# A change to a kernel

A Trainium2 kernel in raw Bass. Each change is traced through the code before it is run; then its result is given, and at the end why.

## The inputs

From the reference program:

~~~python
kernel_name = 'mk_gnn_preln_d2_gnn_r8_7c22e3'
_drawn_inputs = setup_inputs
def setup_inputs(seed: int=0):
    np.random.seed(seed)
    _w = jnp.asarray
    def _rec_inputs():
        import jax
        import jax.numpy as jnp
        _gk = jax.random.key(seed)
        x = -6.415e-05 + 1 * jax.random.normal(jax.random.fold_in(_gk, 1), (6250, 512), jnp.float32)
        _s = jax.random.randint(jax.random.fold_in(_gk, 2), (50000,), 0, 6250, jnp.int32)
        _d = jax.random.randint(jax.random.fold_in(_gk, 3), (50000,), 0, 6250, jnp.int32)
        _loop = jnp.arange(6250, dtype=jnp.int32)
        src = jnp.concatenate([_s, _d, _loop])
        dst = jnp.concatenate([_d, _s, _loop])
        _o = jnp.argsort(dst, stable=True)
        src = src[_o]
        dst = dst[_o]
        edge_weight = jax.random.uniform(jax.random.fold_in(_gk, 13), (106250,), jnp.float32, 0.0, 0.999994)
        return (x, src, dst, edge_weight)
    x, src, dst, edge_weight = _rec_inputs()
    def _L0_gnn_setup():
        import jax, jax.numpy as jnp
        import numpy as np
        N_NODES = 2500
        N_EDGES = 20000
        N_IN = 512
        N_OUT = 512
        key = jax.random.key(seed)
        k1, k2, k3, k4, k5 = jax.random.split(key, 5)
        x = jax.random.normal(k1, (N_NODES, N_IN), dtype=jnp.float32)
        vals = jax.random.uniform(k2, (N_EDGES,), dtype=jnp.float32)
        bound = 1.0 / np.sqrt(N_IN)
        weight = jax.random.uniform(k3, (N_OUT, N_IN), minval=-bound, maxval=bound, dtype=jnp.float32)
        row = jax.random.randint(k4, (N_EDGES,), 0, N_NODES, dtype=jnp.int32)
        col = jax.random.randint(k5, (N_EDGES,), 0, N_NODES, dtype=jnp.int32)
        return {'x': x, 'vals': vals, 'weight': weight, 'row': row, 'col': col}
    _L0_gnn_all = _L0_gnn_setup()
    _L0_gnn_in = {k: v for k, v in _L0_gnn_all.items() if k in ('weight',)}
    del _L0_gnn_all
    def _L1_gnn_setup():
        import jax, jax.numpy as jnp
        import numpy as np
        N_NODES = 6250
        D_IN = 512
        D_OUT = 512
        N_EDGES = 50000
        key = jax.random.key(seed)
        k1, k2, k3, k4 = jax.random.split(key, 4)
        features = jax.random.normal(k1, (N_NODES, D_IN), dtype=jnp.float32)
        limit = float(np.sqrt(6.0 / (D_IN + D_OUT)))
        weight = jax.random.uniform(k2, (D_IN, D_OUT), dtype=jnp.float32, minval=-limit, maxval=limit)
        edge_index = jax.random.randint(k3, (2, N_EDGES), 0, N_NODES, dtype=jnp.int64)
        edge_vals = jax.random.uniform(k4, (N_EDGES,), dtype=jnp.float32)
        return {'features': features, 'weight': weight, 'edge_vals': edge_vals, 'edge_index': edge_index}
    _L1_gnn_all = _L1_gnn_setup()
    _L1_gnn_in = {k: v for k, v in _L1_gnn_all.items() if k in ('weight',)}
    del _L1_gnn_all
    return {'x': x, 'src': src, 'dst': dst, 'edge_weight': edge_weight, 'L0_gnn_weight': _L0_gnn_in['weight'], 'L1_gnn_weight': _L1_gnn_in['weight']}
def setup_inputs(seed=0):
    import zlib
    import numpy as np
    out = dict(_drawn_inputs(seed))
    spreads = {}
    factors = {}
    for name, (base, spread) in spreads.items():
        noise = np.random.default_rng([zlib.crc32(name.encode()), seed]).standard_normal(out[name].shape)
        drawn = base * np.exp(spread * noise) if base else spread * noise
        out[name] = jnp.asarray(drawn.astype(out[name].dtype))
    for name, factor in factors.items():
        out[name] = (out[name] * factor).astype(out[name].dtype)
    return out
~~~

## The kernel

This version passes the check below. Parts that the changes do not touch are left out, as marked.

~~~python
from contextlib import ExitStack
import concourse.bass as bass
from concourse import mybir
from concourse.alu_op_type import AluOpType as ALU
F32 = mybir.dt.float32
F16 = mybir.dt.float16
I32 = mybir.dt.int32
ACT = mybir.ActivationFunctionType
AX = mybir.AxisListType
DVE = mybir.EngineType.DVE
P = 128
NODES = 6250
D = 512
KB = D // P
EDGES = 106250
EPS = 1e-5
TILES = -(-NODES // P)
LAST = NODES - (TILES - 1) * P
EP = 125
EC = EDGES // EP
BC = 50
BLOCKS = EC // BC
GC = 10
GROUPS = BC // GC
BT = 3
SLOT_GROUP = (0, 2, 3)
UNIT_LOG = 2
UNIT = 1 << UNIT_LOG
REC = 2
UCOLS = -(-(-(-(EP * BC) // UNIT) + TILES) // P)
COLS = UCOLS * UNIT
BLOCK_UNITS = UCOLS * P
CHUNK_UNITS_LOG = 7 - UNIT_LOG
CHUNK_UNITS = 1 << CHUNK_UNITS_LOG
MAX_UNITS = (EDGES + (UNIT - 1) * BLOCKS * TILES) // UNIT
U = 12
H = U // 2
CHUNKS = -(-((MAX_UNITS + TILES * (CHUNK_UNITS - 1)) // CHUNK_UNITS) // U) * U
PASSES = CHUNKS // U
SPAN = 18
USE_AT = 11
PART_AT = (3, 5, 8, 10)
BODY = 2 * SPAN
BODIES = CHUNKS // BODY - 1
SPREAD_CHUNKS = BODIES * BODY + U
TCHUNKS = -(-CHUNKS // P) * P
SPILL = CHUNKS * CHUNK_UNITS
OH = BC * TILES
ZW = OH // 2
ZR = 5
UROW = UNIT * REC
TABLE_ROWS = 3 * ZW * P // UROW
TW = TILES + 1
MASKS = 6
assert BT * (BLOCKS - 1) == TILES - 1 and EP * EC == EDGES and BLOCKS * BC == EC and GROUPS * GC == BC
assert BODY % U == 0 and 3 * H == SPAN and 2 * BODIES + 1 == TILES and SPREAD_CHUNKS <= CHUNKS
assert OH % 2 == 0 and ZW % ZR == 0 and SPILL + BLOCKS * BLOCK_UNITS <= TABLE_ROWS
assert EP * BC + TILES * (UNIT - 1) <= BLOCK_UNITS * UNIT and TCHUNKS * CHUNK_UNITS <= TABLE_ROWS
def build_gnn(nc, x, src, dst, edge_weight, w0, w1, out):
    with ExitStack() as ctx:
        def sb(name, shape, dt):
            return ctx.enter_context(nc.sbuf_tensor(name, shape, dt))
        def bcast(ap, axis, n):
            shape = list(ap.shape)
            shape.insert(axis, n)
            return ap.unsqueeze(axis).to_broadcast(shape)
        def sem(name):
            return ctx.enter_context(nc.semaphore(name))
        table = nc.dram_tensor("sorted_units", [TABLE_ROWS, UROW], F32).ap()
        support = [nc.dram_tensor(f"support{n}", [NODES, D], F32).ap() for n in range(2)]
        x1_dram = nc.dram_tensor("x1", [NODES, D], F32).ap()
        chunk_tile_dram = nc.dram_tensor("chunk_tile", [1, TCHUNKS], I32).ap()
        acc = sb("acc", [P, TILES * D], F32)
        onehot = acc[0:EP, 0:BLOCKS * OH // 2].bitcast(F16)
        row_ring = sb("row_ring", [P, U * D], F32)
        rows = [row_ring[:, j * D:(j + 1) * D] for j in range(U)]
        carved = [0]
        def carve(partitions, shape, dt):
            size = 1
            for n in shape:
                size *= n
            at, carved[0] = carved[0], carved[0] + size
            assert carved[0] <= U * D
            ap = row_ring[0:partitions, at:at + size]
            if dt != F32:
                ap = ap.bitcast(dt)
            if len(shape) == 2:
                ap = ap.rearrange("p (a b) -> p a b", a=shape[0])
            if len(shape) == 3:
                ap = ap.rearrange("p (a b c) -> p a b c", a=shape[0], b=shape[1])
            return ap
        work = sb("work", [P, 2 * GC * (P + COLS + REC * COLS)], F32)
        unit_mask = [work[:, u * BLOCKS * TILES:(u + 1) * BLOCKS * TILES].rearrange("p (b t) -> p b t", b=BLOCKS)
                     for u in range(MASKS)]
        sel = work[:, 0:U * P].rearrange("p (j m) -> p j m", j=U)
        perm_row = [work[0:EP, h * GC * P:(h + 1) * GC * P].rearrange("p (k m) -> p k m", k=GC)
                    for h in range(2)]
# ... lines 98 to 154 left out
        spill = sb("spill", [P, BLOCKS], F32)
        before = sb("before", [EP, EP], F16)
        pick = sb("pick", [EP, 2 * P - 1], F16)
        col_before = sb("col_before", [P, BC], F16)
# ... lines 159 to 171 left out
        bank = [ctx.enter_context(nc.psum_tensor(f"bank{i}", [P, D], F32)) for i in range(8)]
# ... lines 173 to 225 left out
        class Layer:
            def __init__(self, n):
                self.n = n
                self.index_staged = sem(f"index_staged{n}")
                self.gathered = [sem(f"gathered{n}_{j}") for j in range(U)]
                self.sel_ready = sem(f"sel_ready{n}")
                self.summed = sem(f"summed{n}")
                self.added = sem(f"added{n}")
        dense = [Dense(0), Dense(1)]
# ... lines 235 to 239 left out
        FILLS = 12
        CONSTANTS = 16
        def wait_alone(eng, signal, value):
            if isinstance(value, int):
                eng.wait_ge(signal, value)
            else:
                value = eng.to_reg(value)
                eng.wait_ge(filled, FILLS)
                eng.wait_ge(signal, value)
# ... lines 249 to 264 left out
        def spans(eng, body):
            body(0)
            body(1)
            with eng.Fori(2, BODIES) as it:
                body(it)
        def rows_of(t):
            return LAST if isinstance(t, int) and t == TILES - 1 else P
        def tile_rows(dram, t, n):
            if isinstance(t, int):
                return dram[t * P:t * P + n, :]
            return dram[bass.ds(t * P, n), :]
        def tile_acc(t, n):
            if isinstance(t, int):
                return acc[0:n, t * D:(t + 1) * D]
            return acc[0:n, bass.ds(t * D, D)]
        @block.sync
        def _(sp):
# ... lines 282 to 290 left out
            def load_tiles(d, source, ring):
                def load(t, j, n):
                    if not isinstance(t, int) or t >= ring:
                        wait_alone(sp, d.hid_ready, t - (ring - 1))
                        if d.n == 1:
                            wait_alone(sp, d.x1_stored[j], (t - j) * 4)
                    sp.dma_start(xin[j][0:n, :], tile_rows(source, t, n)).then_inc(d.x_loaded[j], 16)
                return load
            def store_x1(t, j, n):
                d = dense[1]
                wait_alone(sp, d.x1_ready, t + 1)
                sp.dma_start(tile_rows(x1_dram, t, n), xin[j][0:n, :]).then_inc(d.x1_stored[j], 16)
# ... lines 303 to 320 left out
            def spread():
                d = dense[1]
                def tiles_in_turn(load, store):
                    load(0, 0, 0)
                    load(1, 1, 0)
                    with sp.Fori(0, BODIES - 1) as it:
                        for j in range(2):
                            store(it * 2 + j, j)
                            load(it * 2 + (j + 2), j, it + 1)
                    store(TILES - 3, 0)
                    load(TILES - 1, 0, BODIES)
                    store(TILES - 2, 1)
                    store(TILES - 1, 0)
                def load_x(t, j, uses):
                    if not isinstance(uses, int) or uses:
                        wait_alone(sp, d.hid_ready, t - 1)
                        wait_alone(sp, d.x1_stored[j], uses * 16)
                    sp.dma_start(xin[j][0:rows_of(t), :], tile_rows(x, t, rows_of(t))).then_inc(d.x_loaded[j], 16)
                def store_x1(t, j):
                    wait_alone(sp, d.x1_ready, t + 1)
                    sp.dma_start(tile_rows(x1_dram, t, rows_of(t)), xin[j][0:rows_of(t), :])\
                        .then_inc(d.x1_stored[j], 16)
                tiles_in_turn(load_x, store_x1)
                sp.wait_ge(d.hid_ready, TILES)
                for j in range(2):
                    sp.wait_ge(d.x1_stored[j], 16 * (BODIES + 1 - j))
                def load_x1(t, j, uses):
                    if not isinstance(uses, int) or uses:
                        wait_alone(sp, fin_stored[j], uses * 16)
                    sp.dma_start(xin[j][0:rows_of(t), :], tile_rows(x1_dram, t, rows_of(t)))\
                        .then_inc(fin_loaded[j], 16)
                def store_out(t, j):
                    wait_alone(sp, fin_ready, t + 1)
                    sp.dma_start(tile_rows(out, t, rows_of(t)), xin[j][0:rows_of(t), :]).then_inc(fin_stored[j], 16)
                tiles_in_turn(load_x1, store_out)
                for j in range(2):
                    sp.wait_ge(fin_stored[j], 16 * (BODIES + 1 - j))
            def general():
                load = load_tiles(dense[1], x, 4)
                def load_and_store(t, j, n):
                    load(t, j, n)
                    store_x1(t, j, n)
                load(0, 0, P)
                load(1, 1, P)
                def step(t, j):
                    load(t + 2, (j + 2) % 4, P)
                    store_x1(t, j, P)
                for t in range(4):
                    step(t, t)
                with sp.Fori(1, TILES // 4 - 1) as it:
                    for j in range(4):
                        step(it * 4 + j, j)
                for t in range(TILES - 5, TILES - 3):
                    step(t, t % 4)
                load(TILES - 1, 0, LAST)
                for t in range(TILES - 3, TILES - 1):
                    store_x1(t, t % 4, P)
                store_x1(TILES - 1, 0, LAST)
                sp.wait_ge(dense[1].hid_ready, TILES)
                for j in range(4):
                    sp.wait_ge(dense[1].x1_stored[j], 16 * ((TILES - 1 - j) // 4 + 1))
                def load_x1(t, j, n):
                    if not isinstance(t, int) or t >= 4:
                        wait_alone(sp, fin_stored[j], (t - j) * 4)
                    sp.dma_start(xin[j][0:n, :], tile_rows(x1_dram, t, n)).then_inc(fin_loaded[j], 16)
                tiles_of(load_x1)(sp)
            two_forms(sp, spread, general)
        @block.gpsimd
        def _(pool):
            g = nc.gpsimd
            for buf, value in ((before, 1.0), (pick, 0.0), (col_before, 1.0), (ones16, 1.0), (tile_before, 1.0),
                               (tile_after_neg, -1.0), (tile_chunks, float(CHUNK_UNITS)), (tile_same, 0.0),
                               (ident, 0.0), (zeros, 0.0), (eps, EPS)):
# ... lines 394 to 400 left out
            g.iota(spill[:], pattern=[[BLOCK_UNITS, BLOCKS]], base=SPILL, channel_multiplier=0,
                   allow_small_or_imprecise_dtypes=True).then_inc(constants, 1)
            g.iota(chunk_limit[:], pattern=[[SPAN, TILES]], base=SPAN + USE_AT + 1, channel_multiplier=0,
                   allow_small_or_imprecise_dtypes=True).then_inc(constants, 1)
            pool.wait_ge(filled, FILLS)
            for buf in (before, tile_before, tile_after_neg, tile_chunks, col_before):
                g.affine_select(out=buf[:], in_=buf[:], compare_op=ALU.is_ge, fill=0.0, base=-1,
                                pattern=[[1, buf.shape[1]]], channel_multiplier=-1).then_inc(constants, 1)
            for buf in (tile_same, ident):
                g.affine_select(out=buf[:], in_=buf[:], compare_op=ALU.not_equal, fill=1.0, base=0,
                                pattern=[[1, buf.shape[1]]], channel_multiplier=-1).then_inc(constants, 1)
            g.affine_select(out=pick[:], in_=pick[:], compare_op=ALU.not_equal, fill=1.0, base=-(P - 1),
                            pattern=[[1, 2 * P - 1]], channel_multiplier=0).then_inc(constants, 1)
            pool.wait_ge(constants, 12)
            g.memset(col_before[64:65, :], float(UNIT)).then_inc(constants, 1)
            g.memset(chunk_limit[:, TILES - 1:TILES], float(SPREAD_CHUNKS)).then_inc(constants, 1)
            g.memset(tile_after_neg[:, TILES:TW], 0.0).then_inc(constants, 1)
            g.memset(tile_chunks[:, TILES:TW], 0.0).then_inc(constants, 1)
            pool.wait_ge(constants, CONSTANTS)
            def scatter(b, h):
                wait_alone(pool, units_out, b * 2 + 2)
                for u in range(UCOLS):
                    g.indirect_dma_start(
                        table, bass.IndirectOffsetOnAxis(ap=dest_now[h][:, u:u + 1], axis=0),
                        unit_out[h][:, u * UNIT:(u + 1) * UNIT, :].rearrange("p r v -> p (r v)"), None).then_inc(scattered[h], 16)
            def zero_onehot(b):
                wait_alone(pool, ranked_done, b * GROUPS + GROUPS)
                if isinstance(b, int):
                    g.tensor_copy(acc[:, b * ZW:(b + 1) * ZW].rearrange("p (z w) -> p z w", z=ZR), zeros_wide).then_inc(onehot_zeroed, 1)
                else:
                    g.tensor_copy(acc[:, bass.ds(b * ZW, ZW)].rearrange("p (z w) -> p z w", z=ZR), zeros_wide).then_inc(onehot_zeroed, 1)
            pool.wait_ge(table_zeroed, 48)
            g.memset(acc[:, BLOCKS * ZW:TILES * D], 0.0).then_inc(onehot_zeroed, 1)
            with pool.Fori(0, BLOCKS // 2) as it:
                for h in range(2):
                    zero_onehot(it * 2 + h)
                    scatter(it * 2 + h, h)
            zero_onehot(BLOCKS - 1)
            scatter(BLOCKS - 1, 0)
            def gather_loop(ly, passes):
                def gather(j):
                    g.indirect_dma_start(rows[j][:], None, support[ly.n],
                                         bass.IndirectOffsetOnAxis(ap=staged_index[:, j:j + 1], axis=0))\
                        .then_inc(ly.gathered[j], 16)
                for j in range(2):
                    pool.wait_ge(dense[ly.n].sup_stored[j], 16 * ((TILES - j + 1) // 2))
                for h in range(2):
                    pool.wait_ge(ly.index_staged, h + 1)
                    for j in range(h * H, h * H + H):
                        gather(j)
                with pool.Fori(1, passes) as it:
                    for h in range(2):
                        wait_alone(pool, ly.index_staged, it * 2 + (h + 1))
                        for j in range(h * H, h * H + H):
                            gather(j)
            def zero_acc(t, j, n):
                wait_alone(pool, dense[1].x1_ready, t + 1)
                g.tensor_copy(tile_acc(t, P).rearrange("p (z w) -> p z w", z=KB), bcast(zeros[:, 0:P], 1, KB)).then_inc(acc_zeroed, 1)
            def spread():
                gather_loop(layer[0], SPREAD_CHUNKS // U)
                gather_loop(layer[1], SPREAD_CHUNKS // U)
            def general():
                gather_loop(layer[0], PASSES)
                tiles_of(zero_acc)(pool)
                gather_loop(layer[1], PASSES)
            two_forms(pool, spread, general)
        @block.tensor
        def _(pe):
            mm = nc.tensor.matmul
            pe.wait_ge(constants, CONSTANTS)
            def count_block(b, bank_no, slot):
                pe.wait_ge(onehot_ready, b + 1)
                cols = bank[bank_no][:, bass.ds(slot * TW, TILES)]
                oh = onehot[:, bass.ds(b * OH, OH)].rearrange("p (k t) -> p k t", k=BC)
                for k in range(BC):
                    last = mm(cols, pick[:, P - 1 - k:2 * P - 1 - k], oh[:, k, :], start=(k == 0), stop=(k == BC - 1))
                last.then_inc(counted, 1)
            with pe.Fori(0, 10) as b:
                count_block(b, 0, b)
            with pe.Fori(10, BLOCKS) as b:
                count_block(b, 1, b - 10)
            pe.wait_ge(col_count_ready, 2)
            for b in range(BLOCKS):
                mm(bank[2][0:TILES, b:b + 1], col_count[:, b, 0:TILES], ones16[:], start=True, stop=True)\
                    .then_inc(tile_counts, 1)
            pe.wait_ge(unit_steps, 7)
            for b in range(BLOCKS):
                o = (b % 10) * TW
                mm(bank[3 + b // 10][:, o:o + TW], units_f[:, b:b + 1].to_broadcast([TILES, P]), tile_before[:],
                   start=True, stop=True).then_inc(starts_ready, 1)
            for b in range(BLOCKS):
                o = (b % 10) * TW
                at = bank[5 + b // 10][:, o:o + TW]
                mm(at, units_f[:, b:b + 1].to_broadcast([TILES, P]), tile_after_neg[:], start=True, stop=False)
# ... lines 495 to 510 left out
            def turn_tile(d, t, j, n):
                pe.wait_ge(d.hid_ready, t + 1)
                if not isinstance(t, int) or t >= 2:
                    pe.wait_ge(d.hidt_ready, t - 1)
                for q in range(KB):
                    last = nc.tensor.transpose(bank[j % 2][:, q * P:q * P + n], hid[j % 2][0:n, q * P:(q + 1) * P],
                                               ident[0:n, 0:n])
                last.then_inc(d.turned, 1)
            def product_part(d, t, j, n, q):
                if q == 0:
                    pe.wait_ge(d.hidt_ready, t + 1)
                    if not isinstance(t, int) or t >= 2:
                        pe.wait_ge(d.sup_ready, t - 1)
                part = mm(bank[2 + j % 2][0:n, :], hidt[j % 2][:, q * P:q * P + n], wt[d.n][:, q, :],
                          start=(q == 0), stop=(q == KB - 1))
                if q == KB - 1:
                    part.then_inc(d.product, 1)
            def product(d, t, j, n):
                for q in range(KB):
                    product_part(d, t, j, n, q)
            def dense_phase(d):
                turn_tile(d, 0, 0, P)
                def step(t, j):
                    turn_tile(d, t + 1, (j + 1) % 4, P)
                    product(d, t, j, P)
                for t in range(4):
                    step(t, t)
                with pe.Fori(1, TILES // 4 - 1) as it:
                    for j in range(4):
                        step(it * 4 + j, j)
                for t in range(TILES - 5, TILES - 2):
                    step(t, t % 4)
                turn_tile(d, TILES - 1, 0, LAST)
                product(d, TILES - 2, 3, P)
                product(d, TILES - 1, 0, LAST)
            def rank(b, h, gr):
# ... lines 547 to 550 left out
                at = bank[4 + no]
                mm(at[0:EP, 0:GC * TILES], before[:], onehot[:, bass.ds(group * GC * TILES, GC * TILES)],
                   start=True, stop=False)
                for i in range(GC):
# ... lines 555 to 559 left out
            def permute(b, h, gr):
                if gr == 0 and (not isinstance(b, int) or b >= 2):
                    pe.wait_ge(units_out, b * 2 - 2)
                no = (GROUPS * h + gr) % 2
                pe.wait_ge(perm_ready, b * GROUPS + (gr + 1))
                for i in range(GC):
                    last = mm(bank[6 + h][:, 0:REC * COLS], perm_row[no][:, i, :],
                              perm_val[no][:, i, :, :].rearrange("p v c -> p (v c)"),
                              start=(gr == 0 and i == 0), stop=(gr == GROUPS - 1 and i == GC - 1))
                last.then_inc(permuted, 1)
            def slot(t, j2):
                if not isinstance(t, int) or t < TILES:
                    turn_tile(dense[0], t, j2, P if not isinstance(t, int) or t < TILES - 1 else LAST)
                if not isinstance(t, int) or t >= 1:
                    product(dense[0], t - 1, 1 - j2, LAST if isinstance(t, int) and t == TILES else P)
            def sort_step(b, h, first=False, last=False):
                for gr in range(GROUPS):
                    if gr < GROUPS - 1 and not last:
                        rank(b, h, gr + 1)
                    if gr == GROUPS - 1 and not last and not (isinstance(b, int) and b == BLOCKS - 1):
                        rank(b + 1, 1 - h, 0)
                    for i in range(BT):
                        if SLOT_GROUP[i] == gr and not last and not (isinstance(b, int) and b * BT + i > TILES):
                            slot(b * BT + i, (h + i) % 2)
                    if not first:
                        permute(b - 1, 1 - h, gr)
            rank(0, 0, 0)
            sort_step(0, 0, first=True)
            sort_step(1, 1)
            with pe.Fori(1, BLOCKS // 2 - 1) as it:
                sort_step(it * 2, 0)
                sort_step(it * 2 + 1, 1)
            sort_step(BLOCKS - 3, 0)
            sort_step(BLOCKS - 2, 1)
            sort_step(BLOCKS - 1, 0)
            sort_step(BLOCKS, 1, last=True)
            pe.wait_ge(rows_loaded, 16 * (TCHUNKS // P))
            for half in range(TCHUNKS // P // 4):
                for v in range(REC):
                    for i in range(4):
                        rec = chunk_rows[4 * half + i].rearrange("c (m v) -> c v m", v=REC)[:, v, :]
                        last = nc.tensor.transpose(bank[2 * half + v][:, i * P:(i + 1) * P], rec, ident[:])
                    last.then_inc(rows_turned, 1)
            def chunk(ly, c, j, uses):
                pe.wait_ge(ly.sel_ready, c + 1)
                pe.wait_ge(ly.gathered[j], uses * 16 + 16)
                if not isinstance(c, int) or c >= 4:
                    pe.wait_ge(ly.added, c - 3)
                mm(bank[4 + j % 4][:], sel[:, j, :], rows[j][:], start=True, stop=True).then_inc(ly.summed, 1)
            def spread():
                def layer_spread(ly, d):
                    def body(it):
                        for k in range(2):
                            t = it * 2 + (k - 2)
                            dense_too = d is not None and (not isinstance(it, int) or t >= 0)
                            if dense_too:
                                turn_tile(d, t, k, P)
                            for i in range(SPAN):
                                at = k * SPAN + i
                                chunk(ly, it * BODY + at, at % U, it * (BODY // U) + at // U)
                                if dense_too and i in PART_AT:
                                    product_part(d, t, k, P, PART_AT.index(i))
                    spans(pe, body)
                    if d is not None:
                        turn_tile(d, TILES - 3, 0, P)
                    for j in range(U):
                        chunk(ly, BODIES * BODY + j, j, BODIES * (BODY // U))
                        if d is not None and j in PART_AT:
                            product_part(d, TILES - 3, 0, P, PART_AT.index(j))
                    if d is not None:
                        turn_tile(d, TILES - 2, 1, P)
                        turn_tile(d, TILES - 1, 0, LAST)
                        product(d, TILES - 2, 1, P)
                        product(d, TILES - 1, 0, LAST)
                layer_spread(layer[0], dense[1])
                layer_spread(layer[1], None)
            def general():
                def layer_loop(ly):
                    for j in range(U):
                        chunk(ly, j, j, 0)
                    with pe.Fori(1, PASSES) as it:
                        for j in range(U):
                            chunk(ly, it * U + j, j, it)
                layer_loop(layer[0])
                dense_phase(dense[1])
                layer_loop(layer[1])
            two_forms(pe, spread, general)
        @block.vector
        def _(dve):
            v = nc.vector
            dve.wait_ge(edges_loaded, 48)
            v.tensor_scalar(edge_loc[:], edge_src[:], P - 1, None, ALU.bitwise_and).then_inc(prep, 1)
            dve.wait_ge(prep, 1)
            v.scalar_tensor_tensor(out=edge_dst[:], in0=edge_dst[:], scalar=7, in1=edge_loc[:],
                                   op0=ALU.logical_shift_left, op1=ALU.bitwise_or).then_inc(prep, 1)
            dve.wait_ge(prep, 2)
            v.tensor_scalar(edge_loc[:], edge_src[:], 7, None, ALU.logical_shift_right).then_inc(prep, 1)
            dve.wait_ge(prep, 3)
            v.tensor_copy(edge_tile, edge_loc[:]).then_inc(prep, 1)
            v.tensor_copy(edge_pack, edge_dst[:]).then_inc(prep, 1)
            dve.wait_ge(prep, 5)
            dve.wait_ge(constants, CONSTANTS)
            with dve.Fori(0, BLOCKS) as b:
                v.tensor_tensor(onehot[:, bass.ds(b * OH, OH)].rearrange("p (k t) -> p k t", k=BC),
                                bcast(edge_tile[:, bass.ds(b * BC, BC)], 2, TILES),
                                bcast(iota[0:EP, 0:TILES], 1, BC), ALU.is_equal).then_inc(onehot_ready, 1)
            dve.wait_ge(tile_counts, BLOCKS)
            steps = iter(range(1, 100))
            def counted_step(ins):
                n = next(steps)
                ins.then_inc(unit_steps, 1)
                dve.wait_ge(unit_steps, n)
            counted_step(v.tensor_scalar(units_i[:], bank[2][0:TILES, 0:BLOCKS], float(UNIT - 1), None, ALU.add))
            counted_step(v.tensor_scalar(units_i[:], units_i[:], UNIT_LOG, None, ALU.logical_shift_right))
            counted_step(v.tensor_copy(units_f[:], units_i[:]))
            counted_step(v.tensor_tensor_scan(units_to[:], units_f[:], zeros[0:TILES, 0:BLOCKS], 0.0,
                                              ALU.add, ALU.add))
            v.tensor_scalar(chunks_i[:], units_to[:, BLOCKS - 1:BLOCKS], float(CHUNK_UNITS - 1), None, ALU.add)\
                .then_inc(unit_steps, 1)
            next(steps)
            counted_step(v.tensor_tensor(units_before[:], units_to[:], units_f[:], ALU.subtract))
            v.tensor_scalar(chunks_i[:], chunks_i[:], CHUNK_UNITS_LOG, None, ALU.logical_shift_right).then_inc(prep, 1)
            dve.wait_ge(prep, 6)
            counted_step(v.tensor_copy(chunks_f[:], chunks_i[:]))
            dve.wait_ge(starts_copied, 6)
            def dest_step(n, ins):
                ins.then_inc(dest_steps, 1)
                dve.wait_ge(dest_steps, n)
            uid = bcast(unit_id[:], 1, BLOCKS)
            dest_step(1, v.tensor_tensor(shift_step[:], unit_shift[:, :, 1:TW], unit_shift[:, :, 0:TILES],
                                         ALU.subtract))
            for first in range(0, UCOLS, MASKS):
                some = range(first, min(first + MASKS, UCOLS))
                if first:
                    dve.wait_ge(unit_dest_done, first)
                for u in some:
                    v.scalar_tensor_tensor(out=unit_mask[u - first], in0=unit_start[:, :, 1:TW],
                                           scalar=unit_id[:, u:u + 1], in1=shift_step[:],
                                           op0=ALU.is_le, op1=ALU.mult).then_inc(unit_masked, 1)
                for u in some:
                    dve.wait_ge(unit_masked, u + 1)
                    v.tensor_reduce(unit_dest[:, :, u], unit_mask[u - first], AX.X, ALU.add)\
                        .then_inc(unit_dest_done, 1)
            dve.wait_ge(unit_dest_done, UCOLS)
# ... lines 704 to 708 left out
            dest_step(5, v.tensor_reduce(chunk_tile_f[:], chunk_mask[:, :, 0:TILES - 1], AX.X, ALU.add))
            dest_step(6, v.tensor_scalar(chunk_tile_i[:], chunk_tile_f[:], float(D), None, ALU.mult))
            v.tensor_tensor(tile_late[:], chunk_start[0:1, :], chunk_limit[:], ALU.is_gt).then_inc(late_steps, 1)
            dve.wait_ge(late_steps, 1)
# ... lines 713 to 724 left out
            def scales(d, t, j, n):
                dve.wait_ge(d.std_ready, t + 1)
                v.reciprocal(rstd[0:n, j, :], std[0:n, j, :]).then_inc(d.rstd_ready, 1)
                dve.wait_ge(d.rstd_ready, t + 1)
                v.tensor_scalar(nmr[0:n, j, :], mv[0:n, j, 0:1], rstd[0:n, j, :], -1.0, ALU.mult, ALU.mult)\
                    .then_inc(d.norm_ready, 1)
            def copy_turned(d, t, j, n):
                dve.wait_ge(d.turned, t + 1)
                if not isinstance(t, int) or t >= 2:
                    dve.wait_ge(d.product, t - 1)
                v.tensor_copy(hidt[j % 2][:].rearrange("p (q m) -> p q m", q=KB)[:, :, 0:n],
                              bank[j % 2][:].rearrange("p (q m) -> p q m", q=KB)[:, :, 0:n])\
                    .then_inc(d.hidt_ready, 1)
            def dense_phase(d):
                def norm(t, j, n, use):
                    statistics(d, t, j, n, use)
                    scales(d, t, j, n)
                def step(t, j, it):
                    norm(t + 1, (j + 1) % 4, P, it + (j + 1) // 4)
                    copy_turned(d, t, j, P)
                norm(0, 0, P, 0)
                for t in range(4):
                    step(t, t, 0)
                with dve.Fori(1, TILES // 4 - 1) as it:
                    for j in range(4):
                        step(it * 4 + j, j, it)
                for t in range(TILES - 5, TILES - 2):
                    step(t, t % 4, t // 4)
                norm(TILES - 1, 0, LAST, (TILES - 1) // 4)
                copy_turned(d, TILES - 2, 3, P)
                copy_turned(d, TILES - 1, 0, LAST)
# ... lines 756 to 794 left out
            def slot(t, i):
                if not isinstance(t, int) or t + 1 < TILES:
                    scales(dense[0], t + 1, (i + 1) % BT, LAST if isinstance(t, int) and t + 1 == TILES - 1 else P)
                if isinstance(t, int) and t + 2 < TILES:
                    statistics(dense[0], t + 2, (i + 2) % BT, LAST if t + 2 == TILES - 1 else P, (t + 2) // BT)
            def sort_step(b, h, first=False, last=False):
                for gr in range(GROUPS):
                    for i in range(BT):
                        if SLOT_GROUP[i] == gr and not last:
                            slot(b * BT + i, i)
                            if not isinstance(b, int):
                                statistics(dense[0], b * BT + (i + 2), (i + 2) % BT, P, b + (i + 2) // BT)
                    if not last:
                        rank(b, h, gr)
                    if not first:
                        operands(b - 1, 1 - h, gr)
                if not last:
# ... lines 812 to 814 left out
            statistics(dense[0], 1, 1, P, 0)
            sort_step(0, 0, first=True)
            sort_step(1, 1)
            with dve.Fori(1, BLOCKS // 2 - 1) as it:
# ... lines 819 to 824 left out
            for half in range(TCHUNKS // P // 4):
# ... lines 826 to 828 left out
                dve.wait_ge(table_steps, 2 * half + 1)
                v.tensor_scalar(row_index[:, s], pack_i, 7, None, ALU.logical_shift_right).then_inc(table_ready, 1)
                v.tensor_scalar(loc_i, pack_i, P - 1, None, ALU.bitwise_and).then_inc(table_steps, 1)
                dve.wait_ge(table_steps, 2 * half + 2)
                v.tensor_copy(local_row[:, s], loc_i).then_inc(table_ready, 1)
# ... lines 834 to 836 left out
            def select(ly, c, j):
                if not isinstance(c, int) or c >= U:
                    dve.wait_ge(ly.summed, c - (U - 1))
                v.tensor_scalar(sel[:, j, :], iota[:], local_row[:, bass.ds(c, 1)], weight[:, bass.ds(c, 1)],
                                ALU.is_equal, ALU.mult).then_inc(ly.sel_ready, 1)
            def add(ly, c, j, where):
                dve.wait_ge(ly.summed, c + 1)
                if not isinstance(c, int) or c >= 1:
                    dve.wait_ge(ly.added, c)
                at = acc[:, bass.ds(where, D)]
                v.tensor_tensor(at, bank[4 + j % 4][:], at, ALU.add).then_inc(ly.added, 1)
            def places_of(first):
                _, where = nc.values_load_multi_w_load_instructions(
                    chunk_tile[0:1, bass.ds(first, U)], engines=[DVE], min_val=0, max_val=(TILES - 1) * D,
                    skip_runtime_bounds_check_because="a count of at most TILES - 1 comparisons, times D")
                return where
            def finish(t, j, n, uses):
                dve.wait_ge(fin_loaded[j], uses * 16 + 16)
                v.scalar_tensor_tensor(out=xin[j][0:n, :], in0=tile_acc(t, n), scalar=0.0, in1=xin[j][0:n, :],
                                       op0=ALU.max, op1=ALU.add).then_inc(fin_ready, 1)
            def spread():
                def layer_spread(ly, use, use_more):
                    def body(it):
                        for at in range(BODY):
                            k, i = at // SPAN, at % SPAN
                            if at % U == 0:
                                where = places_of(it * BODY + at)
                            add(ly, it * BODY + at, at % U, where[at % U])
                            select(ly, it * BODY + (at + U), at % U)
                            t = it * 2 + (k - 1)
                            if isinstance(it, int) and t < 0:
                                continue
                            if i == USE_AT:
                                dve.wait_ge(ly.added, it * BODY + (at + 1))
                                use(t, 1 - k, it + (k - 1))
                            if i == USE_AT + 2:
                                use_more(t, 1 - k)
                    for j in range(U):
                        select(ly, j, j)
                    spans(dve, body)
                    where = places_of(BODIES * BODY)
                    for j in range(U):
                        add(ly, BODIES * BODY + j, j, where[j])
                    dve.wait_ge(ly.added, SPREAD_CHUNKS)
                    use(TILES - 2, 1, BODIES - 1)
                    use(TILES - 1, 0, BODIES)
                    use_more(TILES - 2, 1)
                    use_more(TILES - 1, 0)
                d = dense[1]
                layer_spread(layer[0], lambda t, j, uses: statistics(d, t, j, rows_of(t), uses),
                             lambda t, j: scales(d, t, j, rows_of(t)))
                dve.wait_ge(acc_zeroed, TILES)
                layer_spread(layer[1], lambda t, j, uses: finish(t, j, rows_of(t), uses), lambda t, j: None)
            def general():
                def layer_loop(ly):
                    def one(it):
                        where = places_of(it * U)
                        for j in range(U):
                            add(ly, it * U + j, j, where[j])
                            select(ly, it * U + (U + j), j)
                    for j in range(U):
                        select(ly, j, j)
                    one(0)
                    with dve.Fori(1, PASSES - 1) as it:
                        one(it)
                    where = places_of((PASSES - 1) * U)
                    for j in range(U):
                        add(ly, (PASSES - 1) * U + j, j, where[j])
                    dve.wait_ge(ly.added, CHUNKS)
                layer_loop(layer[0])
                dense_phase(dense[1])
                dve.wait_ge(acc_zeroed, TILES)
                layer_loop(layer[1])
                for t in range(4):
                    finish(t, t, P, 0)
                with dve.Fori(1, TILES // 4) as it:
                    for j in range(4):
                        finish(it * 4 + j, j, P, it)
                finish(TILES - 1, 0, LAST, TILES // 4)
            two_forms(dve, spread, general)
        @block.scalar
        def _(act):
# ... lines 919 to 938 left out
            for kb in range(KB):
                act.wait_ge(w0t_ready, KB * (kb + 1))
                a.copy(wt[0][:, kb, :], bank[0][:]).then_inc(w0_copied, 1)
            def root(d, t, j, n):
                act.wait_ge(d.mv_ready, t + 1)
                a.activation(std[0:n, j, :], mv[0:n, j, 1:2], ACT.Sqrt, bias=eps[0:n, :]).then_inc(d.std_ready, 1)
            def hidden(d, t, j, j2, n):
                act.wait_ge(d.norm_ready, t + 1)
                if not isinstance(t, int) or t >= 2:
                    act.wait_ge(d.turned, t - 1)
                a.activation(hid[j2][0:n, :], xin[j][0:n, :], ACT.Relu, bias=nmr[0:n, j, :],
                             scale=rstd[0:n, j, :]).then_inc(d.hid_ready, 1)
            def copy_turned(d, t, j2, n):
                act.wait_ge(d.turned, t + 1)
                if not isinstance(t, int) or t >= 2:
                    act.wait_ge(d.product, t - 1)
                a.copy(hidt[j2][:].rearrange("p (q m) -> p q m", q=KB)[:, :, 0:n],
                       bank[j2][:].rearrange("p (q m) -> p q m", q=KB)[:, :, 0:n]).then_inc(d.hidt_ready, 1)
            def store(d, t, j2, n):
                act.wait_ge(d.product, t + 1)
                if not isinstance(t, int):
                    act.wait_ge(d.sup_stored[j2], (t - j2) * 8)
                elif t >= 2:
                    act.wait_ge(d.sup_stored[j2], (t - j2) * 8)
                a.copy(sup[j2][0:n, :], bank[2 + j2][0:n, :]).then_inc(d.sup_ready, 1)
                act.wait_ge(d.sup_ready, t + 1)
                act.dma_start(tile_rows(support[d.n], t, n), sup[j2][0:n, :]).then_inc(d.sup_stored[j2], 16)
            def dense_phase(d):
                def norm(t, j, n):
                    root(d, t, j, n)
                    hidden(d, t, j, j % 2, n)
                norm(0, 0, P)
                norm(1, 1, P)
                def step(t, j):
                    norm(t + 2, (j + 2) % 4, P)
                    store(d, t, j % 2, P)
                for t in range(4):
                    step(t, t)
                with act.Fori(1, TILES // 4 - 1) as it:
                    for j in range(4):
                        step(it * 4 + j, j)
                for t in range(TILES - 5, TILES - 3):
                    step(t, t % 4)
                norm(TILES - 1, 0, LAST)
                for t in range(TILES - 3, TILES - 1):
                    store(d, t, t % 2, P)
                store(d, TILES - 1, 0, LAST)
            def units(b, h):
                act.wait_ge(permuted, b * GROUPS + GROUPS)
# ... lines 988 to 991 left out
                a.copy(unit_out[h][:], bank[6 + h][:, 0:REC * COLS]
                       .rearrange("p (v c) -> p c v", v=REC)).then_inc(units_out, 1)
                a.copy(dest_now[h][:], unit_dest_i[:, bass.ds(b * UCOLS, UCOLS)]).then_inc(units_out, 1)
            def slot(t, i, j2):
                d, some = dense[0], not isinstance(t, int)
                if some or t + 1 < TILES:
                    hidden(d, t + 1, (i + 1) % BT, 1 - j2, LAST if not some and t + 1 == TILES - 1 else P)
                if some or t < TILES:
                    copy_turned(d, t, j2, LAST if not some and t == TILES - 1 else P)
                if some or t + 2 < TILES:
                    root(d, t + 2, (i + 2) % BT, LAST if not some and t + 2 == TILES - 1 else P)
                if some or t >= 1:
                    store(d, t - 1, 1 - j2, LAST if not some and t == TILES else P)
            def sort_step(b, h, first=False, last=False):
                for i in range(BT):
                    if not last and not (isinstance(b, int) and b * BT + i > TILES):
                        slot(b * BT + i, i, (h + i) % 2)
                    if i == 0 and not (isinstance(b, int) and b < 2):
                        units(b - 2, h)
                if last:
                    units(BLOCKS - 1, 0)
            act.wait_ge(w0t_ready, KB * KB)
            act.wait_ge(dest_steps, 6)
            root(dense[0], 0, 0, P)
            hidden(dense[0], 0, 0, 0, P)
            root(dense[0], 1, 1, P)
            sort_step(0, 0, first=True)
            sort_step(1, 1)
            with act.Fori(1, BLOCKS // 2 - 1) as it:
                sort_step(it * 2, 0)
                sort_step(it * 2 + 1, 1)
            sort_step(BLOCKS - 3, 0)
            sort_step(BLOCKS - 2, 1)
            sort_step(BLOCKS - 1, 0)
            sort_step(BLOCKS, 1, last=True)
            for half in range(TCHUNKS // P // 4):
                act.wait_ge(rows_turned, 2 * half + 2)
                a.copy(weight[:, half * D:(half + 1) * D], bank[2 * half + 1][:]).then_inc(table_ready, 1)
            act.wait_ge(table_ready, 6)
            def stage(ly, first, h):
                if not isinstance(first, int) or first >= U:
                    act.wait_ge(ly.summed, first - H)
                a.copy(staged_index[:, h * H:(h + 1) * H], row_index[:, bass.ds(first, H)]).then_inc(ly.index_staged, 1)
            def spread():
                d = dense[1]
                def zero_acc(t):
                    act.wait_ge(d.x1_ready, t + 1)
                    a.copy(tile_acc(t, P).rearrange("p (z w) -> p z w", z=KB), bcast(zeros[:, 0:P], 1, KB))\
                        .then_inc(acc_zeroed, 1)
                def layer_spread(ly, with_tiles):
                    def body(it):
                        for k in range(2):
                            t = it * 2 + (k - 1)
                            now = with_tiles and (not isinstance(it, int) or t >= 0)
                            before = with_tiles and (not isinstance(it, int) or t >= 1)
                            if before:
                                copy_turned(d, t - 1, k, P)
                            stage(ly, it * BODY + (k * SPAN + U), k)
                            stage(ly, it * BODY + (k * SPAN + U + H), 1 - k)
                            if now:
                                root(d, t, 1 - k, P)
                                zero_acc(t)
                            if before:
                                store(d, t - 1, k, P)
                            if now:
                                hidden(d, t, 1 - k, 1 - k, P)
                            stage(ly, it * BODY + (k * SPAN + 2 * U), k)
                    stage(ly, 0, 0)
                    stage(ly, H, 1)
                    spans(act, body)
                    if with_tiles:
                        copy_turned(d, TILES - 3, 0, P)
                        store(d, TILES - 3, 0, P)
                        for t in range(TILES - 2, TILES):
                            root(d, t, t % 2, rows_of(t))
                        for t in range(TILES - 2, TILES):
                            hidden(d, t, t % 2, t % 2, rows_of(t))
                        for t in range(TILES - 2, TILES):
                            copy_turned(d, t, t % 2, rows_of(t))
                            zero_acc(t)
                        for t in range(TILES - 2, TILES):
                            store(d, t, t % 2, rows_of(t))
                layer_spread(layer[0], True)
                layer_spread(layer[1], False)
            def general():
                def stage_indices(ly):
                    stage(ly, 0, 0)
                    stage(ly, H, 1)
                    with act.Fori(1, PASSES) as it:
                        for h in range(2):
                            stage(ly, it * U + h * H, h)
                stage_indices(layer[0])
                dense_phase(dense[1])
                stage_indices(layer[1])
                def store_out(t, j, n):
                    act.wait_ge(fin_ready, t + 1)
                    act.dma_start(tile_rows(out, t, n), xin[j][0:n, :]).then_inc(fin_stored[j], 16)
                tiles_of(store_out)(act)
                for j in range(4):
                    act.wait_ge(fin_stored[j], 16 * ((TILES - 1 - j) // 4 + 1))
            two_forms(act, spread, general)
def kernel(x, src, dst, edge_weight, L0_gnn_weight, L1_gnn_weight):
    import numpy as np
    import concourse.bacc as bacc
    from concourse.bass_utils import run_bass_kernel_spmd as run
    nc = bacc.Bacc("TRN2", target_bir_lowering=False, num_devices=1)
    arrays = {"x": x, "src": src, "dst": dst, "edge_weight": edge_weight, "w0": L0_gnn_weight, "w1": L1_gnn_weight}
    arrays = {f"in_{k}": np.ascontiguousarray(a) for k, a in arrays.items()}
    args = [nc.dram_tensor(k, a.shape, mybir.dt.from_np(a.dtype), kind="ExternalInput").ap()
            for k, a in arrays.items()]
    out = nc.dram_tensor("out_0", (NODES, D), F32, kind="ExternalOutput").ap()
    build_gnn(nc, *args, out)
    return run(nc, [arrays], core_ids=[0]).results[0]["out_0"]
~~~

## The check

Each version is built for the chip and then run in the instruction-level simulator with its race detector on. The run must end, and the outputs must be finite and agree with the reference within bounds. A version can fail by a data race, a semaphore race, a deadlock, NaN or inf, wrong values, a read of memory that it has not written, or a refusal by the build. The simulator fills memory that was never written with NaN and refuses most reads of bytes that still belong to an earlier tile.

## Change 1, to the kernel above

~~~diff
--- before.py
+++ after.py
@@ -34,12 +34,13 @@
 CHUNK_UNITS = 1 << CHUNK_UNITS_LOG
 MAX_UNITS = (EDGES + (UNIT - 1) * BLOCKS * TILES) // UNIT
 U = 12
-H = U // 2
+H = 3
+PARTS = U // H
 CHUNKS = -(-((MAX_UNITS + TILES * (CHUNK_UNITS - 1)) // CHUNK_UNITS) // U) * U
 PASSES = CHUNKS // U
 SPAN = 18
 USE_AT = 11
-PART_AT = (3, 5, 8, 10)
+PART_AT = (2, 6, 9, 13)
 BODY = 2 * SPAN
 BODIES = CHUNKS // BODY - 1
 SPREAD_CHUNKS = BODIES * BODY + U
@@ -53,7 +54,7 @@
 TW = TILES + 1
 MASKS = 6
 assert BT * (BLOCKS - 1) == TILES - 1 and EP * EC == EDGES and BLOCKS * BC == EC and GROUPS * GC == BC
-assert BODY % U == 0 and 3 * H == SPAN and 2 * BODIES + 1 == TILES and SPREAD_CHUNKS <= CHUNKS
+assert BODY % U == 0 and SPAN == 6 * H and PARTS == 4 and 2 * BODIES + 1 == TILES and SPREAD_CHUNKS <= CHUNKS
 assert OH % 2 == 0 and ZW % ZR == 0 and SPILL + BLOCKS * BLOCK_UNITS <= TABLE_ROWS
 assert EP * BC + TILES * (UNIT - 1) <= BLOCK_UNITS * UNIT and TCHUNKS * CHUNK_UNITS <= TABLE_ROWS
 def build_gnn(nc, x, src, dst, edge_weight, w0, w1, out):
@@ -444,13 +445,13 @@
                         .then_inc(ly.gathered[j], 16)
                 for j in range(2):
                     pool.wait_ge(dense[ly.n].sup_stored[j], 16 * ((TILES - j + 1) // 2))
-                for h in range(2):
+                for h in range(PARTS):
                     pool.wait_ge(ly.index_staged, h + 1)
                     for j in range(h * H, h * H + H):
                         gather(j)
                 with pool.Fori(1, passes) as it:
-                    for h in range(2):
-                        wait_alone(pool, ly.index_staged, it * 2 + (h + 1))
+                    for h in range(PARTS):
+                        wait_alone(pool, ly.index_staged, it * PARTS + (h + 1))
                         for j in range(h * H, h * H + H):
                             gather(j)
             def zero_acc(t, j, n):
@@ -1030,7 +1031,7 @@
             act.wait_ge(table_ready, 6)
             def stage(ly, first, h):
                 if not isinstance(first, int) or first >= U:
-                    act.wait_ge(ly.summed, first - H)
+                    act.wait_ge(ly.summed, first + (H - U))
                 a.copy(staged_index[:, h * H:(h + 1) * H], row_index[:, bass.ds(first, H)]).then_inc(ly.index_staged, 1)
             def spread():
                 d = dense[1]
@@ -1046,18 +1047,16 @@
                             before = with_tiles and (not isinstance(it, int) or t >= 1)
                             if before:
                                 copy_turned(d, t - 1, k, P)
-                            stage(ly, it * BODY + (k * SPAN + U), k)
-                            stage(ly, it * BODY + (k * SPAN + U + H), 1 - k)
-                            if now:
-                                root(d, t, 1 - k, P)
-                                zero_acc(t)
-                            if before:
-                                store(d, t - 1, k, P)
-                            if now:
-                                hidden(d, t, 1 - k, 1 - k, P)
-                            stage(ly, it * BODY + (k * SPAN + 2 * U), k)
-                    stage(ly, 0, 0)
-                    stage(ly, H, 1)
+                            for m in range(6):
+                                if m == 4 and now:
+                                    root(d, t, 1 - k, P)
+                                    zero_acc(t)
+                                    hidden(d, t, 1 - k, 1 - k, P)
+                                if m == 5 and before:
+                                    store(d, t - 1, k, P)
+                                stage(ly, it * BODY + (k * SPAN + U + m * H), (2 * k + m) % PARTS)
+                    for h in range(PARTS):
+                        stage(ly, h * H, h)
                     spans(act, body)
                     if with_tiles:
                         copy_turned(d, TILES - 3, 0, P)
@@ -1075,10 +1074,10 @@
                 layer_spread(layer[1], False)
             def general():
                 def stage_indices(ly):
-                    stage(ly, 0, 0)
-                    stage(ly, H, 1)
+                    for h in range(PARTS):
+                        stage(ly, h * H, h)
                     with act.Fori(1, PASSES) as it:
-                        for h in range(2):
+                        for h in range(PARTS):
                             stage(ly, it * U + h * H, h)
                 stage_indices(layer[0])
                 dense_phase(dense[1])
~~~

### Trace

1. Hunks in order.
- Constants: `H` 6→3, new `PARTS = 4`, `PART_AT` (3,5,8,10)→(2,6,9,13). This touches the `staged_index` columns and where the dense product (banks 2/3, semaphore `product`) sits among the chunks.
- Assert: `SPAN == 6 * H and PARTS == 4`.
- Pool `gather_loop`: four groups of three gathers, waiting on `index_staged`.
- ACT `stage`: the wait becomes `summed >= first + (H - U)`.
- ACT `layer_spread`: six stages per span; `root`, `zero_acc` and `hidden` come before m=4, `store` before m=5; the prologue has four stages.
- ACT `stage_indices`: four groups.

2. Constants. TILES = 49 and MAX_UNITS = (106250+2499)//4 = 27187. (27187+1519)//32 = 897, which the floor-of-negative form raises to 898, and rounding to twelves gives CHUNKS = 900. BODIES = 24, SPREAD_CHUNKS = 876, PASSES = 75. In the assert, 18 = 6·3, 12//3 = 4 and 2·24+1 = 49 all hold, so the build goes on.

3. Do the stage slots agree with the gathers? Body stages have first = 36·it + 18k + 12 + 3m, and first/3 mod 4 = (2k+m) mod 4, which is the slot passed.
- it=0, k=0 stages 12,15,18,21,24,27 into slots 0,1,2,3,0,1.
- k=1 stages 30.. into slots 2,3,0,1,2,3.
- The last body ends with first = 828+18+12+15 = 873, covering chunks to 875.

ACT increments `index_staged` 4+24·12 = 292 times. Pool runs 73 passes and its last wait is 72·4+4 = 292. These agree.

4. Can a stage overwrite indices still in use, or a gather overwrite rows still being read? Stage `first` replaces the columns of chunks first-12 to first-10. `summed >= first - 9` means chunk first-10 has been multiplied, and each chunk's matmul waits on `ly.gathered[j]` at `uses * 16 + 16`, so those gathers have landed. The same fact frees rows[j], and Pool gets it through `index_staged`. First trip: first=12 waits for 3. This is closed by `act.wait_ge(ly.summed, first + (H - U))`.

5. Does the new ACT order block in a middle span? Let base = 36it+18k and t = 2it+k-1.
- PE starts with `turn_tile` of tile t-1, which needs `hid_ready >= t`. ACT gave that in the previous span.
- ACT `copy_turned(t-1)` follows. Stages m=0..3 wait for summed base+3, +6, +9 and +12. Chunks to base+11 were staged in the previous span, so PE can reach them.
- PE's q=0 part after i=2 needs `hidt_ready >= t`, given by that copy, and `sup_ready >= t-2`, from two spans earlier.
- DVE runs `statistics` at i=11, then ACT `root`. DVE `scales` comes at i=13, whose chunk m=0 has staged. ACT `hidden` follows.
- Stage m=4 needs summed base+15. `store(t-1)` needs product t, from the part after i=13. PE reaches both without stage m=5.

No cycle here: in a full span all four values of `PART_AT` fall below SPAN = 18.

6. Are the reused buffers still protected after `hidden` moved before `store`? hid is guarded by `turned >= t-1` and sup by `sup_stored[j2]`. `zero_acc(t)` still waits on `x1_ready`. USE_AT is unchanged, so the condition that tile t has its sums by chunk 18t+30 is too. `statistics` itself is left out, but nothing in it changed. These points hold.

7. Is `PART_AT` used over any shorter range than a span? Yes, in the PE tail of `layer_spread`:
`for j in range(U):` with `if d is not None and j in PART_AT: product_part(d, TILES - 3, 0, P, PART_AT.index(j))`.
Here j runs 0..11. With (2,6,9,13), parts q=0, 1 and 2 are issued at j=2, 6 and 9; j=13 never occurs. Part q=3 of tile 46 is missing, and with it `if q == KB - 1: part.then_inc(d.product, 1)`. The old tuple ended at 10 and fitted.

8. What is `product` then? In the spans PE handles t = 2it+k-2, from 0 to 46+1-2 = 45, so 46 increments. Tile 46 adds none, so `product` is 46 when PE leaves the tail loop.

9. Who waits? The ACT tail is `copy_turned(d, TILES - 3, 0, P)` and then `store(d, TILES - 3, 0, P)`, whose first line is `act.wait_ge(d.product, t + 1)`, that is 47. ACT stops at 46.

PE next runs `turn_tile(d, TILES - 2, 1, P)`, whose `pe.wait_ge(d.hid_ready, t + 1)` needs 48. `hid_ready` counts one per `hidden`. The spans give t up to 2·23+1-1 = 46, so the count is 47. `hidden(47)` stands on ACT after `store(46)`. The later products of tiles 47 and 48, which could have raised `product` to 47, stand on PE after this turn.

So ACT waits for PE and PE for ACT, with no other incrementer. DVE waits in `scales` for `std_ready` of tile 47, whose `root` is also after that store. Pool waits for `sup_stored` before layer 1, and SP for `hid_ready`.

10. Is the spread form the one taken? `two_forms` is left out; the printed `late_steps` comparison suggests a choice by chunk starts. The indices are uniform: about 106250/4 units plus padding gives near 26,900 units, or 840 chunks, plus about half a chunk for each of 49 tiles, near 864, below 876. Interior tiles advance about 17.7 chunks each against a limit of 18t+30, with spread of one or two chunks. The spread form is the natural choice.

The general form does not use `PART_AT`. Its stages give 4+74·4 = 300 increments against Pool's 74·4+4 = 300, so it would run.

11. Could something fail before the stall? The unfinished group in bank 2 is not read, since the store never passes its wait. No earlier unordered access was found in steps 3 to 6. The forecast is a hang at the end of layer 0 in the spread form: ACT on `product >= 47`, PE on `hid_ready >= 48`, on every schedule. What doubt remains lies in the unseen choice of form.

Verdict before the run: it deadlocks (chance of passing: 3 in 100).

### Result

The version deadlocked.

~~~text
DeadlockException: Deadlock detected!
simulate(): machine quiescent with 17 timeline(s) still parked — deadlock:
  core 0 I-11422: parked on SemWait { wait: SyncWait { sync_type: semaphore, id: 174, ant_name: Some("product1"), wait_mode: sem_ge_imm, wait_value: Some(47), wait_reg: None }, receive_overhead_ns: 4 }
  core 0 I-212: parked on SemWait { wait: SyncWait { sync_type: semaphore, id: 171, ant_name: Some("hid_ready1"), wait_mode: sem_ge_imm, wait_value: Some(49), wait_reg: None }, receive_overhead_ns: 0 }
  core 0 I-3916: parked on SemWait { wait: SyncWait { sync_type: semaphore, id: 171, ant_name: Some("hid_ready1"), wait_mode: sem_ge_imm, wait_value: Some(48), wait_reg: None }, receive_overhead_ns: 12 }
  core 0 I-7711: parked on SemWait { wait: SyncWait { sync_type: semaphore, id: 168, ant_name: Some("std_ready1"), wait_mode: sem_ge_imm, wait_value: Some(48), wait_reg: None }, receive_overhead_ns: 7 }
[cut]
~~~

## Trying a fix

Steps 7 to 9 found it: I-11422 is ACT's `store` of tile 46 on `product1` 47; `hid_ready1` 48 is PE's turn, 49 SP's final wait; `std_ready1` 48 is DVE's. The message is cut. PE must issue the fourth part before turning tile 47.

~~~diff
--- before.py
+++ after.py
@@ -629,4 +629,7 @@
                             product_part(d, TILES - 3, 0, P, PART_AT.index(j))
                     if d is not None:
+                        for q, at in enumerate(PART_AT):
+                            if at >= U:
+                                product_part(d, TILES - 3, 0, P, q)
                         turn_tile(d, TILES - 2, 1, P)
                         turn_tile(d, TILES - 1, 0, LAST)
~~~

After chunk 875, PE issues q=3 with `stop` set, so `product` reaches 47; ACT stores tile 46 and goes on to `root` and `hidden` of tile 47. All chunks are already staged, so the later part blocks none. Tiles 47 and 48 bring `product` to 49, and the full spans keep one part each. The left-out `statistics` and a hidden ordering fault in layer 1 are the remaining risk, which looks small. Chance of passing: 92 in 100.

The patched version passed the check.

The run confirms the cure: tile 46 gets its fourth part and the spread form runs to the end, though not on a chip. The part is no longer set among the tail's chunks. Two wordings were false: "SP's final wait" is `sp.wait_ge(d.hid_ready, TILES)`, before the `x1` reloads, and "the full spans keep one part each" should say four. Besides the span body and this tail, no printed loop tests `PART_AT`.

## Why change 1 failed

Every value of a tuple of loop positions must be reached by each loop that tests it, or its part must be issued after that loop. The rule comes from the code: `PART_AT` serves spans of 18 chunks and a tail of 12. The old tuple ended at 10, inside both. The wait cycle is in the program's own semaphores, so a chip would hang too.

The trace in hindsight. Steps 7 to 9 decided it. Step 2 has one false detail: "which the floor-of-negative form raises to 898". The inner division is a plain floor, 28706 // 32 = 897; only the rounding to twelves goes up, and CHUNKS is still 900. Step 10 rested on the left-out `two_forms` and on an estimate of the chunk counts. The first result settles that the spread form was taken, since the parked waits are those of its tail. Step 6 left `statistics` unseen; the patched version keeps the same stage order and clears the check.

To carry over. When a tuple of loop positions at which work is issued is changed, compare its largest value with the trip count of every loop that tests it, shorter tails included, and see which increment hangs on the last position.
